# Deeper software pipeline in the first layer's edge pass: chunk look-ahead on the tensor, scalar and vector engines

A Trainium2 kernel in raw Bass, reviewed for correctness before it was run.

## The reference

~~~python
import numpy as np
import jax
import jax.numpy as jnp
def _softmax(x, axis=-1):
    return jax.nn.softmax(x, axis=axis)
def _gelu(x):
    return jax.nn.gelu(x, approximate=True)
def _silu(x):
    return jax.nn.silu(x)
def _sigmoid(x):
    return jax.nn.sigmoid(x)
def _layernorm(x, axis=-1, eps=1e-05):
    m = jnp.mean(x, axis=axis, keepdims=True)
    v = jnp.var(x, axis=axis, keepdims=True)
    return (x - m) / jnp.sqrt(v + eps)
def _scatter_add(tgt, idx, src, axis=0):
    return tgt.at[idx].add(src)
def _segment_sum(src, seg, n):
    return jax.ops.segment_sum(src, seg, n)
kernel_name = 'mk_gnn_resnorm_d2_gnn_r8_0d7f06'
def setup_inputs(seed: int=0):
    np.random.seed(seed)
    _w = jnp.asarray
    def _rec_inputs():
        import jax
        import jax.numpy as jnp
        _gk = jax.random.key(seed)
        x = -0.000202 + 1 * jax.random.normal(jax.random.fold_in(_gk, 1), (12500, 128), jnp.float32)
        _s = jax.random.randint(jax.random.fold_in(_gk, 2), (100000,), 0, 12500, jnp.int32)
        _d = jax.random.randint(jax.random.fold_in(_gk, 3), (100000,), 0, 12500, jnp.int32)
        _loop = jnp.arange(12500, dtype=jnp.int32)
        src = jnp.concatenate([_s, _d, _loop])
        dst = jnp.concatenate([_d, _s, _loop])
        _o = jnp.argsort(dst, stable=True)
        src = src[_o]
        dst = dst[_o]
        edge_attr_128 = -4.21973e-05 + 0.999841 * jax.random.normal(jax.random.fold_in(_gk, 11), (212500, 128), jnp.float32)
        return (x, src, dst, edge_attr_128)
    x, src, dst, edge_attr_128 = _rec_inputs()
    def _L0_gnn_setup():
        import jax, jax.numpy as jnp
        import numpy as np
        NUM_HEADS = 8
        BN_EPS = 1e-05
        ATTN_EPS = 1e-06
        key = jax.random.key(seed)
        N, E, D = (6250, 75000, 128)
        ks = jax.random.split(key, 7)
        s = 1.0 / np.sqrt(D).astype(np.float32)
        return {'x': jax.random.normal(ks[0], (N, D), jnp.float32), 'edge_attr': jax.random.normal(ks[1], (E, D), jnp.float32), 'WQ': jax.random.normal(ks[2], (D, D), jnp.float32) * s, 'WK': jax.random.normal(ks[3], (D, D), jnp.float32) * s, 'WV': jax.random.normal(ks[4], (D, D), jnp.float32) * s, 'WE': jax.random.normal(ks[5], (D, D), jnp.float32) * s, 'bn_gamma': jnp.ones((D,), jnp.float32), 'bn_beta': jnp.zeros((D,), jnp.float32), 'edge_index': jax.random.randint(ks[6], (2, E), 0, N, dtype=jnp.int32)}
    _L0_gnn_all = _L0_gnn_setup()
    _L0_gnn_in = {k: v for k, v in _L0_gnn_all.items() if k in ('WQ', 'WK', 'WV', 'WE', 'bn_gamma', 'bn_beta')}
    del _L0_gnn_all
    def _L1_gnn_setup():
        import jax, jax.numpy as jnp
        import numpy as np
        NEG_SLOPE = 0.2
        BN_EPS = 1e-05
        SM_EPS = 1e-16
        def _bn_relu(h, gamma, beta):
            mu = h.mean(axis=0)
            var = ((h - mu) ** 2).mean(axis=0)
            return jax.nn.relu((h - mu) * jax.lax.rsqrt(var + BN_EPS) * gamma + beta)
        N, E, C = (6250, 100000, 128)
        key = jax.random.key(seed)
        ks = jax.random.split(key, 12)
        s = 1.0 / np.sqrt(C)
        return {'x': jax.random.normal(ks[0], (N, C), jnp.float32), 'edge_index': jax.random.randint(ks[1], (2, E), 0, N, jnp.int64), 'W': jax.random.uniform(ks[2], (C, C), jnp.float32, -s, s), 'att_src': jax.random.uniform(ks[3], (C,), jnp.float32, -s, s), 'att_dst': jax.random.uniform(ks[4], (C,), jnp.float32, -s, s), 'bias_gat': jnp.zeros((C,), jnp.float32), 'W1': jax.random.uniform(ks[5], (C, C), jnp.float32, -s, s), 'b1': jax.random.uniform(ks[6], (C,), jnp.float32, -s, s), 'g1': jnp.ones((C,), jnp.float32), 'be1': jnp.zeros((C,), jnp.float32), 'W2': jax.random.uniform(ks[7], (C, C), jnp.float32, -s, s), 'b2': jax.random.uniform(ks[8], (C,), jnp.float32, -s, s), 'g2': jnp.ones((C,), jnp.float32), 'be2': jnp.zeros((C,), jnp.float32)}
    _L1_gnn_all = _L1_gnn_setup()
    _L1_gnn_in = {k: v for k, v in _L1_gnn_all.items() if k in ('W', 'att_src', 'att_dst', 'bias_gat', 'W1', 'b1', 'g1', 'be1', 'W2', 'b2', 'g2', 'be2')}
    del _L1_gnn_all
    return {'x': x, 'src': src, 'dst': dst, 'edge_attr_128': edge_attr_128, 'L0_gnn_WQ': _L0_gnn_in['WQ'], 'L0_gnn_WK': _L0_gnn_in['WK'], 'L0_gnn_WV': _L0_gnn_in['WV'], 'L0_gnn_WE': _L0_gnn_in['WE'], 'L0_gnn_bn_gamma': _L0_gnn_in['bn_gamma'], 'L0_gnn_bn_beta': _L0_gnn_in['bn_beta'], 'L1_gnn_W': _L1_gnn_in['W'], 'L1_gnn_att_src': _L1_gnn_in['att_src'], 'L1_gnn_att_dst': _L1_gnn_in['att_dst'], 'L1_gnn_bias_gat': _L1_gnn_in['bias_gat'], 'L1_gnn_W1': _L1_gnn_in['W1'], 'L1_gnn_b1': _L1_gnn_in['b1'], 'L1_gnn_g1': _L1_gnn_in['g1'], 'L1_gnn_be1': _L1_gnn_in['be1'], 'L1_gnn_W2': _L1_gnn_in['W2'], 'L1_gnn_b2': _L1_gnn_in['b2'], 'L1_gnn_g2': _L1_gnn_in['g2'], 'L1_gnn_be2': _L1_gnn_in['be2']}
def reference(x, src, dst, edge_attr_128, L0_gnn_WQ, L0_gnn_WK, L0_gnn_WV, L0_gnn_WE, L0_gnn_bn_gamma, L0_gnn_bn_beta, L1_gnn_W, L1_gnn_att_src, L1_gnn_att_dst, L1_gnn_bias_gat, L1_gnn_W1, L1_gnn_b1, L1_gnn_g1, L1_gnn_be1, L1_gnn_W2, L1_gnn_b2, L1_gnn_g2, L1_gnn_be2):
    import jax
    import jax.numpy as jnp
    def _L0_gnn_ref(x, edge_attr, WQ, WK, WV, WE, bn_gamma, bn_beta, edge_index):
        import jax, jax.numpy as jnp
        import numpy as np
        NUM_HEADS = 8
        BN_EPS = 1e-05
        ATTN_EPS = 1e-06
        N, D = x.shape
        H = NUM_HEADS
        dh = D // H
        Q = (x @ WQ).reshape(N, H, dh)
        K = (x @ WK).reshape(N, H, dh)
        V = (x @ WV).reshape(N, H, dh)
        Eh = (edge_attr @ WE).reshape(-1, H, dh)
        src, dst = (edge_index[0], edge_index[1])
        score = K[src] * Q[dst] / jnp.sqrt(jnp.float32(dh)) * Eh
        score = jnp.exp(jnp.clip(score.sum(-1, keepdims=True), -5.0, 5.0))
        msg = V[src] * score
        wV = jax.ops.segment_sum(msg, dst, num_segments=N)
        Z = jax.ops.segment_sum(score, dst, num_segments=N)
        h_attn = (wV / (Z + ATTN_EPS)).reshape(N, D)
        h = x + h_attn
        mean = h.mean(axis=0)
        var = jnp.mean((h - mean) ** 2, axis=0)
        return (h - mean) * jax.lax.rsqrt(var + BN_EPS) * bn_gamma + bn_beta
    def _L1_gnn_ref(x, edge_index, W, att_src, att_dst, bias_gat, W1, b1, g1, be1, W2, b2, g2, be2):
        import jax, jax.numpy as jnp
        import numpy as np
        NEG_SLOPE = 0.2
        BN_EPS = 1e-05
        SM_EPS = 1e-16
        def _bn_relu(h, gamma, beta):
            mu = h.mean(axis=0)
            var = ((h - mu) ** 2).mean(axis=0)
            return jax.nn.relu((h - mu) * jax.lax.rsqrt(var + BN_EPS) * gamma + beta)
        N = x.shape[0]
        loops = jnp.arange(N, dtype=edge_index.dtype)
        src = jnp.concatenate([edge_index[0], loops])
        dst = jnp.concatenate([edge_index[1], loops])
        xl = x @ W
        a_src = xl @ att_src
        a_dst = xl @ att_dst
        e = jax.nn.leaky_relu(a_src[src] + a_dst[dst], NEG_SLOPE)
        m = jax.ops.segment_max(e, dst, num_segments=N)
        e = jnp.exp(e - m[dst])
        denom = jax.ops.segment_sum(e, dst, num_segments=N)
        alpha = e / (denom[dst] + SM_EPS)
        out = jax.ops.segment_sum(alpha[:, None] * xl[src], dst, num_segments=N) + bias_gat
        h = _bn_relu(out @ W1 + b1, g1, be1)
        h = _bn_relu(h @ W2 + b2, g2, be2)
        return h + x
    edge_index = jnp.stack([src, dst])
    x = _layernorm(x + _L0_gnn_ref(x, edge_attr_128, L0_gnn_WQ, L0_gnn_WK, L0_gnn_WV, L0_gnn_WE, L0_gnn_bn_gamma, L0_gnn_bn_beta, edge_index), axis=-1)
    x = _layernorm(x + _L1_gnn_ref(x, edge_index, L1_gnn_W, L1_gnn_att_src, L1_gnn_att_dst, L1_gnn_bias_gat, L1_gnn_W1, L1_gnn_b1, L1_gnn_g1, L1_gnn_be1, L1_gnn_W2, L1_gnn_b2, L1_gnn_g2, L1_gnn_be2), axis=-1)
    return x
_drawn_inputs = setup_inputs
def setup_inputs(seed=0):
    import zlib
    import numpy as np
    out = dict(_drawn_inputs(seed))
    spreads = {'L0_gnn_bn_gamma': (1.0, 0.2),
     'L0_gnn_bn_beta': (0.0, 0.1),
     'L1_gnn_bias_gat': (0.0, 0.8),
     'L1_gnn_g1': (1.0, 0.2),
     'L1_gnn_be1': (0.0, 0.279),
     'L1_gnn_g2': (1.0, 0.2),
     'L1_gnn_be2': (0.0, 0.1)}
    factors = {'L1_gnn_b1': 8.0, 'L1_gnn_b2': 8.0}
    for name, (base, spread) in spreads.items():
        noise = np.random.default_rng([zlib.crc32(name.encode()), seed]).standard_normal(out[name].shape)
        drawn = base * np.exp(spread * noise) if base else spread * noise
        out[name] = jnp.asarray(drawn.astype(out[name].dtype))
    for name, factor in factors.items():
        out[name] = (out[name] * factor).astype(out[name].dtype)
    return out
~~~

## The kernel before

This version passed the check below.

Parts that the change does not touch are left out, as marked.

~~~python
from contextlib import ExitStack
import concourse.bass as bass
from concourse import mybir
F32 = mybir.dt.float32
I32 = mybir.dt.int32
ALU = mybir.AluOpType
ACT = mybir.ActivationFunctionType
AX = mybir.AxisListType.X
P = 128
D = 128
H = 8
DH = D // H
N = 12500
E = 212500
G = 512
NG = -(-N // G)
NP = NG * G
T = G // P
NB = NP // P
CE = 512
K = CE // P
U, V = 8, 16
B = 8
STAGES = 3
NC = -(-(-(-E // CE)) // V) * V
CR = 104
CJ = NC // CR
W = 64
SG = N // NG
ROW1 = 132
LAST = E - (NC - 1) * CE
FAR_ROW = 32
SHIFTS = N // W + 1
FAR = 1.0e6
MASKED = -1.0e30
NORM_EPS = 1e-5
PIECES = ((0, 3), (3, 12), (12, NG))
DEN_PIECES = ((0, 2), (2, 9), (9, 17), (17, NG))
XK_PIECES = ((0, 2), (2, 6), (6, 11), (11, 18), (18, NG))
LEAD = 2
DMA_LEAD = 16
ATTN_EPS = 1e-6
SM_EPS = 1e-16
ROW0 = 2 * D + H
SLOPE = 0.2
CLIP = 5.0
assert V % U == 0 and U == B and NG * SG == N and (NG - 5) % 4 == 0 and CR * CJ == NC and LAST <= P and NG % 2 == 1
WQ, WK, WV, WE, W1G, WM1, WM2 = range(7)
(GAMMA0, BETA0, ASRC, ADST, BGAT, B1, G1, BE1, B2, G2, BE2) = range(11)
class Steps:
    def __init__(self, eng, sem, start=0):
        self.eng, self.sem, self.start, self.n = eng, sem, start, 0
    def ordered(self, ins):
        self.n += 1
        ins.then_inc(self.sem, 1)
        self.eng.wait_ge(self.sem, self.start + self.n)
def alone(eng, passed):
    eng.sem_inc(passed, 1)
def lead(eng, sems, by):
    for sem in sems:
        eng.sem_inc(sem, by)
def counted(nc, ctx, m, name):
    m["used"].append(ctx.enter_context(nc.semaphore(name)))
    return m["used"][-1]
def over_groups(eng, body):
    with eng.Fori(0, NG // 2) as turn:
        body(turn * 2, 0)
        body(turn * 2 + 1, 1)
    body(NG - 1, 0)
def over_groups_ahead(eng, body, slots=2):
    with eng.Fori(0, (NG - 5) // slots) as turn:
        for s in range(slots):
            body(turn * slots + s, s)
    for g in range(NG - 5, NG):
        body(g, g % slots)
def exists(g):
    return not isinstance(g, int) or g < NG
def over_chunks(eng, body, last, slots):
    turns = last // slots - 1
    with eng.Fori(0, turns) as turn:
        for u in range(slots):
            body(turn * slots + u, u, False)
    for c in range(turns * slots, last):
        body(c, c % slots, True)
def over_far_windows(eng, m, body):
    most = eng.value_load(m["base_row"][FAR_ROW:FAR_ROW + 1, NC:NC + 1], min_val=0, max_val=N - 1)
    with eng.If(most >= W):
        with eng.register() as visit:
            eng.reg_mov(visit, 0)
            def windows(c):
                reach = eng.value_load(m["base_row"][FAR_ROW:FAR_ROW + 1, bass.ds(c, 1)], min_val=0, max_val=N - 1)
                with eng.If(reach >= W):
                    with eng.Fori(1, reach // W + 1) as j:
                        eng.reg_add(visit, visit, 1)
                        body(c, j, eng.snap(visit, min_val=1, max_val=NC * SHIFTS))
            with eng.Fori(0, NC - 1) as c:
                windows(c)
            windows(NC - 1)
def window_base(nc, eng, m, c, j):
# ... lines 100 to 117 left out
def build(nc, xt, xk, src_cols, dst_rows, dst_cols, edges, weights, vectors, out):
    with ExitStack() as ctx:
        def sb(name, shape, dt=F32):
            return ctx.enter_context(nc.sbuf_tensor(name, shape, dt))
        def dram(name, shape, dt=F32):
            return nc.dram_tensor(name, shape, dt, kind="Internal").ap()
# ... lines 124 to 145 left out
        m["passed"] = ctx.enter_context(nc.semaphore("passed"))
        m["rows_in"] = [ctx.enter_context(nc.semaphore(f"rows_in{i}")) for i in range(V)]
# ... lines 148 to 162 left out
def edges0(nc, m, xk, src_cols, dst_rows, dst_cols, edges, weights, vectors):
    with ExitStack() as ctx:
        sem = lambda name: counted(nc, ctx, m, name)
        sb = lambda name, shape, dt=F32: ctx.enter_context(nc.sbuf_tensor(name, shape, dt))
        ps = lambda name, shape: ctx.enter_context(nc.psum_tensor(name, shape, F32))
# ... lines 168 to 197 left out
        hot_ready, hott_ready = sem("hot_ready"), sem("hott_ready")
        sums_out, turned = sem("sums_out"), sem("spread_and_turned")
        gated, scored = sem("gated"), sem("scored")
        weighed, valued, summed, added = sem("weighed"), sem("valued"), sem("summed"), sem("added")
# ... lines 202 to 222 left out
        def _(sp):
# ... lines 224 to 266 left out
            def body(c, v, peeled):
                if v == 0:
                    load_bases(sp, m, bases[0:V - 4] if peeled else bases, c + 4)
                sp.wait_ge(turned, c + 1)
                if not (peeled and c + 4 >= NC):
                    load_local(c + 4, v)
                    load_edges(c + 4, v)
                    load_window(v, v)
                if v % B == 5 and not (peeled and c + 11 >= NC):
                    sp.wait_ge(kv_in[7], landed(c, v % U, 16 * K, U))
                    load_src((c - v) * K + (v // B + 2) * (B * K), v // B)
            over_chunks(sp, body, NC, V)
        @block.gpsimd
        def _(pool):
# ... lines 281 to 289 left out
            nc.gpsimd.iota(line[:], pattern=[[0, 1]], base=0, channel_multiplier=1,
                           allow_small_or_imprecise_dtypes=True).then_inc(made, 1)
            pool.wait_ge(scratch_free, 1)
            pool.wait_ge(local_stored, 16)
            nc.gpsimd.memset(acc[:, 0], 0.0).then_inc(clear, 1)
            def gather(c, v, last=False):
                u, i = v % U, v // B
                if u == 0:
                    pool.wait_ge(src_in[i], landed(c, v, 16, V))
                alone(pool, m["passed"])
                for k in range(-(-LAST // P) if last else K):
                    nc.gpsimd.indirect_dma_start(
                        out=kv[:, u, k, 0:2 * D], out_offset=None, in_=m["kv_table"],
                        in_offset=bass.IndirectOffsetOnAxis(ap=idx[:, i, u * K + k:u * K + k + 1],
                                                            axis=0)).then_inc(kv_in[u], 16)
            for s in range(STAGES):
                pool.wait_ge(kv_stored[s], 16 * (-(-(NG - s) // STAGES)))
            for u in range(U):
                gather(u, u)
            def body(c, v, peeled):
                pool.wait_ge(summed, c + 1 + LEAD)
                gather(c + U, (v + U) % V, peeled and c + U == NC - 1)
            over_chunks(pool, body, NC - U, V)
            pool.wait_ge(made, 5)
            pool.wait_ge(clear, 1)
        @block.tensor
        def _(pe):
            lead(pe, [summed], LEAD)
            wkv = m["w"][:, WK:WV + 1, :].rearrange("p a d -> p (a d)")
            pe.wait_ge(weights_in, 32)
            for g in range(NG):
                for piece, (first, end) in enumerate(XK_PIECES):
                    if g == first:
                        pe.wait_ge(xk_in[piece], 16)
                if g >= 2:
                    pe.wait_ge(taken, 2 * g - 2)
                for k in range(T):
                    mm = nc.tensor.matmul(ps_pair[:, g % 2, k // 2, at(k % 2, 2 * D)], nodes_x[:, g, k], wkv, start=True, stop=True)
                    if k % 2 == 1:
                        mm.then_inc(projected, 1)
            for g in range(NG):
                pe.wait_ge(taken, 2 * NG - 2 + g // 2 * 2 if g < 4 else 2 * NG + g - 3)
                for k in range(T):
                    mm = nc.tensor.matmul(ps_pair[:, 1 - g % 4 // 2, g % 2, at(k, D)], nodes_x[:, g, k], m["w"][:, WQ], start=True, stop=True)
                mm.then_inc(projected, 1)
            pe.wait_ge(made, 5)
            pe.wait_ge(taken, 3 * NG)
            def spread_out(c, u, first=False):
                b = u % 2
                pe.wait_ge(edge_in[u % 4], landed(c, u % 4, 16, 4))
                if not first:
                    pe.wait_ge(gated, c - 1 + LEAD)
                for k in range(K):
                    nc.tensor.matmul(ps_eh[:, b, k], eat[:, u % 4, at(k, P)], m["w"][:, WE], start=True, stop=True)
                pe.wait_ge(window_in[u % 4], landed(c, u % 4, 16, 4))
                pe.wait_ge(hott_ready, c + 1)
                for k in range(K):
                    mm = nc.tensor.matmul(ps_q[:, b, k], hott[:, b, at(k, P)], qw[:, u % 4], start=True, stop=True)
                if first:
                    mm.then_inc(turned, 1)
            def sum_up(c, u):
                b = u % 2
                pe.wait_ge(hot_ready, c + 1)
                pe.wait_ge(valued, c + 1)
                pe.wait_ge(sums_out, c - 1 + LEAD)
                for k in range(K):
                    mm = nc.tensor.matmul(ps_sum[0:W, b, 0:D + H], hot[:, u % 4, k], kv[:, u, k, D:ROW0],
                                          start=(k == 0), stop=(k == K - 1))
                mm.then_inc(summed, 1)
            def turn_sums(c, u):
                b = u % 2
                pe.wait_ge(sums_out, c + 1 + LEAD)
                pe.wait_ge(added, c - 1 + LEAD)
                nc.tensor.matmul(ps_turn[:, b, 0:W], sums[:, b, 0:D], m["ident"][0:W, 0:W], start=True, stop=True)
                nc.tensor.matmul(ps_turn[0:H, b, W:2 * W], sums[:, b, D:D + H], m["ident"][0:W, 0:W],
                                 start=True, stop=True).then_inc(turned, 1)
            spread_out(0, 0, True)
            spread_out(1, 1, True)
            def body(c, u, peeled):
                sum_up(c, u)
                if not (peeled and c + 2 >= NC):
                    spread_out(c + 2, (u + 2) % U)
                turn_sums(c, u)
            over_chunks(pe, body, NC, U)
        @block.scalar
        def _(act):
            act.dma_start(m["w"][:], weights).then_inc(weights_in, 16)
            for piece, (first, end) in enumerate(XK_PIECES):
                act.dma_start(acc[:, 1, first * G:end * G], xk[:, first * G:end * G]).then_inc(xk_in[piece], 16)
            act.dma_start(m["vec"][:], vectors).then_inc(weights_in, 16)
            lead(act, [sums_out], LEAD)
            for g in range(NG):
                if g >= STAGES:
                    act.wait_ge(kv_stored[g % STAGES], 16 * (g // STAGES))
                for half in range(2):
                    act.wait_ge(projected, 2 * g + half + 1)
                    nc.scalar.activation(kv_out[:, g % STAGES, 2 * half:2 * half + 2].rearrange("p k d -> p (k d)"),
                                         ps_pair[:, g % 2, half], ACT.Identity).then_inc(taken, 1)
            for g in range(NG):
                if g >= 2:
                    act.wait_ge(q_stored[g % 2], 16 * (g // 2))
                act.wait_ge(projected, 2 * NG + g + 1)
                nc.scalar.activation(q_out[:, g % 2].rearrange("p k d -> p (k d)"), ps_pair[:, 1 - g % 4 // 2, g % 2],
                                     ACT.Identity, scale=DH ** -0.5).then_inc(taken, 1)
            def keep_sums(c, u):
                b = u % 2
                act.wait_ge(summed, c + 1 + LEAD)
                act.wait_ge(turned, c - 1 + LEAD)
                nc.scalar.copy(sums[:, b], ps_sum[0:W, b, 0:D + H]).then_inc(sums_out, 1)
            def weigh(c, u):
                act.wait_ge(scored, c + 1)
                nc.scalar.activation(kv[:, u, :, 2 * D:ROW0], score[:, u % 2].rearrange("p (k h) -> p k h", h=H),
                                     ACT.Exp).then_inc(weighed, 1)
            weigh(0, 0)
            def body(c, u, peeled):
                keep_sums(c, u)
                if not (peeled and c + 1 >= NC):
                    weigh(c + 1, (u + 1) % U)
            over_chunks(act, body, NC, U)
        @block.vector
        def _(dve):
            do = Steps(dve, step).ordered
            dve.wait_ge(rows_in, 16)
            do(nc.vector.tensor_copy(rows, rows_i))
            do(nc.vector.tensor_scalar(low, rows, 0.0, FAR, ALU.is_lt, ALU.mult))
            do(nc.vector.tensor_tensor(low, low, rows, ALU.add))
            do(nc.vector.tensor_reduce(base_f[0:CR, :], low, AX, ALU.min))
            do(nc.vector.tensor_reduce(far_f[0:CR, :], rows, AX, ALU.max))
            do(nc.vector.tensor_copy(base_i[0:CR, :], base_f[0:CR, :]))
            do(nc.vector.tensor_tensor(far_f[0:CR, :], far_f[0:CR, :], base_f[0:CR, :], ALU.subtract))
            nc.vector.tensor_copy(far_i[0:CR, :], far_f[0:CR, :]).then_inc(base_ready, 1)
            dve.wait_ge(base_ready, 1)
            nc.vector.tensor_tensor(low, rows, base_f[0:CR, :].unsqueeze(2).to_broadcast([CR, CJ, CE]),
                                    ALU.subtract).then_inc(local_ready, 1)
            dve.wait_ge(cols_in, 16)
            do(nc.vector.tensor_copy(m["dst_local"][:], cols_i))
            dve.sem_inc(scratch_free, 1)
            dve.wait_ge(base_back, 48)
            do(nc.vector.tensor_copy(base_all[:], base_all_i[:]))
            do(nc.vector.tensor_tensor(m["dst_local"][:], m["dst_local"][:],
                                       base_all[:].unsqueeze(2).to_broadcast([P, NC, K]), ALU.subtract))
            reach = far_row[FAR_ROW:FAR_ROW + 1]
            do(nc.vector.tensor_copy(reach[:, 0:NC], m["base_row"][FAR_ROW:FAR_ROW + 1, 0:NC]))
            do(nc.vector.tensor_reduce(reach[:, NC:NC + 1], reach[:, 0:NC], AX, ALU.max))
            do(nc.vector.tensor_copy(m["base_row"][FAR_ROW:FAR_ROW + 1, NC:NC + 1], reach[:, NC:NC + 1]))
            dve.wait_ge(made, 5)
            do(nc.vector.memset(ps_turn[:, :, 0:2 * W], 0.0))
            do(nc.vector.tensor_copy(ps_iota, m["iota"][:]))
            lead(dve, [gated, added], LEAD)
            def one_hot(c, u):
                nc.vector.tensor_tensor(hot[:, u % 4],
                                        m["dst_local"][:, bass.ds(c, 1), :].rearrange("p a k -> p (a k)")
                                        .unsqueeze(2).to_broadcast([P, K, W]),
                                        ps_iota.unsqueeze(1).to_broadcast([P, K, W]),
                                        ALU.is_equal).then_inc(hot_ready, 1)
            def one_hot_turned(c, u):
                dve.wait_ge(local_in[u % 4], landed(c, u % 4, 16, 4))
                nc.vector.tensor_scalar(hott[:, u % 2], local[:, u % 4], line[0:W], None, ALU.is_equal).then_inc(hott_ready, 1)
            def attend(c, u):
                b = u % 2
                short = 16 * (K - -(-LAST // P)) if isinstance(c, int) and c == NC - 1 else 0
                flat = lambda v: v.rearrange("p k d -> p (k d)")
                dve.wait_ge(turned, c + 1)
                dve.wait_ge(kv_in[u], landed(c, u, 16 * K, U) - short)
                nc.vector.tensor_tensor(prod[:].rearrange("p (k d) -> p k d", d=D), ps_q[:, b],
                                        kv[:, u, :, 0:D], ALU.mult).then_inc(mult, 1)
                dve.wait_ge(mult, c * 2 + 1)
                nc.vector.tensor_tensor(prod[:], prod[:], flat(ps_eh[:, b]), ALU.mult).then_inc(gated, 1)
                dve.wait_ge(gated, c + 1 + LEAD)
                nc.vector.tensor_reduce(score[:, b], prod[:].rearrange("p (h d) -> p h d", d=DH), AX,
                                        ALU.add).then_inc(mult, 1)
                dve.wait_ge(mult, c * 2 + 2)
                nc.vector.tensor_scalar(score[:, b], score[:, b], CLIP, -CLIP, ALU.min, ALU.max).then_inc(scored, 1)
            def value(c, u):
                dve.wait_ge(weighed, c + 1)
                values = kv[:, u, :, D:2 * D].rearrange("p k (h d) -> p k h d", d=DH)
                nc.vector.tensor_tensor(values, values, kv[:, u, :, 2 * D:ROW0].unsqueeze(3).to_broadcast([P, K, H, DH]),
                                        ALU.mult).then_inc(valued, 1)
            bases = base_registers(dve, regs, U, "dve0_base")
            def add_up(c, u):
                b = u % 2
                window = acc[:, 0:2, bass.ds(known_base(nc, dve, bases[u]), W)]
                dve.wait_ge(turned, c + 1 + LEAD)
                dve.wait_ge(added, c + LEAD)
                nc.vector.tensor_tensor(window, window, ps_turn[:, b, 0:2 * W].rearrange("p (a w) -> p a w", w=W),
                                        ALU.add).then_inc(added, 1)
            for c in range(3):
                one_hot(c, c)
            one_hot_turned(0, 0)
            one_hot_turned(1, 1)
            dve.wait_ge(projected, 3 * NG)
            nc.vector.memset(acc[:, 1], ATTN_EPS).then_inc(clear, 1)
            attend(0, 0)
            one_hot_turned(2, 2)
            value(0, 0)
            dve.wait_ge(clear, 2)
            def body(c, u, peeled):
                if u == 0:
                    load_bases(dve, m, bases, c)
                if not (peeled and c + 1 >= NC):
                    attend(c + 1, (u + 1) % U)
                if not (peeled and c + 3 >= NC):
                    one_hot(c + 3, (u + 3) % U)
                    one_hot_turned(c + 3, (u + 3) % U)
                if not (peeled and c + 1 >= NC):
                    value(c + 1, (u + 1) % U)
                add_up(c, u)
            over_chunks(dve, body, NC, U)
def far_windows0(nc, m, src_cols, edges):
    with ExitStack() as ctx:
        sem = lambda name: counted(nc, ctx, m, name)
        sb = lambda name, shape, dt=F32: ctx.enter_context(nc.sbuf_tensor(name, shape, dt))
        ps = lambda name, shape: ctx.enter_context(nc.psum_tensor(name, shape, F32))
        src_in, edge_in, kv_in = sem("far0_src_in"), sem("far0_edge_in"), sem("far0_kv_in")
        hot_ready, turned, copied = sem("far0_hot_ready"), sem("far0_turned"), sem("far0_copied")
        spread, scored, weighed = sem("far0_spread"), sem("far0_scored"), sem("far0_weighed")
        valued, summed, added, step = sem("far0_valued"), sem("far0_summed"), sem("far0_added"), sem("far0_step")
        idx = sb("far0_idx", [P, K], I32)
        eat = sb("far0_eat", [P, CE])
        qw = sb("far0_qw", [W, D])
        kv = sb("far0_kv", [P, K, 2 * D])
        nodes = sb("far0_nodes", [P, W])
        hot = sb("far0_hot", [P, K, W])
        hott = sb("far0_hott", [W, CE])
        prod, score, pex = sb("far0_prod", [P, K, D]), sb("far0_score", [P, K * H]), sb("far0_pex", [P, K, H])
        ps_hott = ps("far0_ps_hott", [P, CE])
        ps_eh, ps_q, ps_sum = ps("far0_ps_eh", [P, K, D]), ps("far0_ps_q", [P, K, D]), ps("far0_ps_sum", [P, CE])
        block = ctx.enter_context(nc.Block())
        @block.sync
        def _(sp):
            def body(c, j, visit):
                sp.dma_start(idx[:], src_cols[:, at(c, K)]).then_inc(src_in, 16)
                base = window_base(nc, sp, m, c, j)
                sp.dma_start(qw[:], m["q_table"][bass.ds(base, W), :]).then_inc(edge_in, 16)
                sp.dma_start(eat[:], edges[bass.ds(c, 1)].rearrange("a d e -> d (a e)")).then_inc(edge_in, 16)
                sp.wait_ge(added, visit * 2)
            over_far_windows(sp, m, body)
        @block.gpsimd
        def _(pool):
            def body(c, j, visit):
                pool.wait_ge(src_in, visit * 16)
                alone(pool, m["passed"])
                for k in range(K):
                    nc.gpsimd.indirect_dma_start(
                        out=kv[:, k], out_offset=None, in_=m["kv_table"],
                        in_offset=bass.IndirectOffsetOnAxis(ap=idx[:, k:k + 1], axis=0)).then_inc(kv_in, 16)
            over_far_windows(pool, m, body)
        @block.tensor
        def _(pe):
            def body(c, j, visit):
                pe.wait_ge(edge_in, visit * 32)
                pe.wait_ge(hot_ready, visit)
                alone(pe, m["passed"])
                for k in range(K):
                    mm = nc.tensor.transpose(ps_hott[0:W, at(k, P)], hot[:, k], m["ident"][:])
                mm.then_inc(turned, 1)
                pe.wait_ge(copied, visit)
                alone(pe, m["passed"])
                for k in range(K):
                    nc.tensor.matmul(ps_q[:, k], hott[:, at(k, P)], qw[:], start=True, stop=True)
                for k in range(K):
                    mm = nc.tensor.matmul(ps_eh[:, k], eat[:, at(k, P)], m["w"][:, WE], start=True, stop=True)
                mm.then_inc(spread, 1)
                pe.wait_ge(valued, visit)
# ... lines 554 to 561 left out
        def _(act):
            def body(c, j, visit):
                act.wait_ge(turned, visit)
                nc.scalar.copy(hott[:], ps_hott[0:W, :]).then_inc(copied, 1)
                act.wait_ge(scored, visit)
# ... lines 567 to 611 left out
def nodes0(nc, m, xt):
    with ExitStack() as ctx:
        done_with, m["used"] = m["used"], []
        sem = lambda name: counted(nc, ctx, m, name)
        sb = lambda name, shape, dt=F32: ctx.enter_context(nc.sbuf_tensor(name, shape, dt))
        ps = lambda name, shape: ctx.enter_context(nc.psum_tensor(name, shape, F32))
# ... lines 618 to 818 left out
def edges1(nc, m, src_cols):
    with ExitStack() as ctx:
        sem = lambda name: ctx.enter_context(nc.semaphore(name))
        sb = lambda name, shape, dt=F32: ctx.enter_context(nc.sbuf_tensor(name, shape, dt))
        ps = lambda name, shape: ctx.enter_context(nc.psum_tensor(name, shape, F32))
# ... lines 824 to 827 left out
        summed_logit, leaky, off_ready, masked = sem("summed_logit"), sem("leaky"), sem("off_ready"), sem("masked")
        largest, turned, column = sem("largest"), sem("max_turned_and_spread"), sem("max_column")
        max_step, shifted = sem("max_step"), sem("shifted")
        weighed, summed, rescaled, added, set_up = sem("weighed1"), sem("summed1"), sem("rescaled"), sem("added1"), sem("set_up")
# ... lines 832 to 860 left out
        def _(sp):
# ... lines 862 to 880 left out
            def body(c, u, peeled):
                if u % U == 0 and not (peeled and c + U >= NC):
                    load_bases(sp, m, bases, c + U)
                sp.wait_ge(largest, c + 1)
                if not (peeled and c + U >= NC):
                    load_window(u % U)
                if u % B == 0 and not (peeled and c + 2 * B >= NC):
                    sp.wait_ge(xl_in[u + B - 1], landed(c, u, 16 * K, V) + past[u + B - 1])
                    load_src((c - u) * K + (u // B + 2) * (B * K), u // B)
# ... lines 890 to 893 left out
        def _(pool):
# ... lines 895 to 905 left out
            def body(c, u, peeled):
                pool.wait_ge(summed, c + 1 + LEAD)
                gather(c + V, u, peeled and c + V == NC - 1)
            over_chunks(pool, body, NC - V, V)
        @block.tensor
        def _(pe):
            lead(pe, [summed], LEAD)
            nc.tensor.matmul(ps_tops[0:NB, 0, 0:P], both[:, :, 1], m["ident"][:], start=True, stop=True).then_inc(ad_turned, 1)
            def spread_rate(g):
# ... lines 915 to 943 left out
            def turn_top(c, u):
                pe.wait_ge(largest, c + 1)
                nc.tensor.matmul(ps_top[0:W, u % 2, 0:P], top[:, u % 2], m["ident"][:], start=True, stop=True).then_inc(turned, 1)
            def spread_max(c, u):
                pe.wait_ge(column, c + 1)
                mm = nc.tensor.matmul(ps_max[:, u % 2, 0:W], col[:, u % 2:u % 2 + 1].to_broadcast([W, P]),
                                      m["ident"][0:W, 0:W], start=True, stop=True)
                if isinstance(c, int) and c == NC - 1:
                    mm.then_inc(turned, 1)
            def sum_up(c, u):
                b = u % 2
                pe.wait_ge(slots_summed, c + 1)
# ... lines 956 to 961 left out
            turn_top(3, 3)
            sum_up(0, 0)
            def body(c, u, peeled):
                if not (peeled and c + 3 >= NC):
                    spread_max(c + 3, (u + 3) % V)
                if not (peeled and c + 4 >= NC):
                    turn_top(c + 4, (u + 4) % V)
                if not (peeled and c + 1 >= NC):
                    sum_up(c + 1, (u + 1) % V)
            over_chunks(pe, body, NC, V)
        @block.scalar
        def _(act):
            lead(act, [weighed], LEAD)
            act.wait_ge(ad_turned, 1)
            nc.scalar.copy(ad, ps_tops[0:NB, 0, 0:P]).then_inc(ad_copied, 1)
# ... lines 977 to 982 left out
            bases = base_registers(act, regs, V + 2, "act1_base")
            def weigh(c, u, j, first=False):
                b = u % 2
                base = known_base(nc, act, bases[j])
                act.wait_ge(shifted, c + 1)
                if not first:
                    act.wait_ge(summed, c - 1 + LEAD)
                nc.scalar.copy(third[:, bass.ds(base, W)], newm[:, b]).then_inc(max_written, 1)
                nc.scalar.activation(fade[:, u % 4], drop[:, b], ACT.Exp)
                nc.scalar.activation(pw[:, b], lg[:, u % 4], ACT.Exp).then_inc(weighed, 1)
            def logits(c, u, first=False):
                if not first:
                    act.wait_ge(weighed, c - 3 + LEAD)
                act.wait_ge(ad_in[u % U], landed(c, u % U, 16, U))
                short = 16 * (K - -(-LAST // P)) if isinstance(c, int) and c == NC - 1 else 0
                act.wait_ge(xl_in[u], landed(c, u, 16 * K, V) + past[u] - short)
                for k in range(K):
# ... lines 1000 to 1003 left out
            load_bases(act, m, bases[0:2], 0)
            weigh(0, 0, 0, True)
            weigh(1, 1, 1, True)
            logits(4, 4)
            def body(c, u, peeled):
                if u == 0:
                    load_bases(act, m, bases[0:V] if peeled else bases, c)
                if not (peeled and c + 2 >= NC):
                    weigh(c + 2, (u + 2) % V, u + 2)
                if not (peeled and c + 5 >= NC):
                    logits(c + 5, (u + 5) % V)
            over_chunks(act, body, NC, V)
        @block.vector
        def _(dve):
# ... lines 1018 to 1030 left out
            for g in range(NG):
                make_x1(g)
                if g % 5 == 4 and g >= 10:
                    set_ones(g // 5 - 2)
            set_ones(NG // 5 - 2)
# ... lines 1036 to 1057 left out
            def max_column(c, u):
                b = u % 2
                dve.wait_ge(turned, c + 1)
                nc.vector.tensor_reduce(col[:, b:b + 1], ps_top[0:W, b, 0:P], AX, ALU.max).then_inc(column, 1)
            bases = base_registers(dve, regs, U + 2, "dve1_base")
            def new_max(c, u, j, first=False):
                b = u % 2
                running = third[:, bass.ds(known_base(nc, dve, bases[j]), W)]
                if not first:
                    dve.wait_ge(max_written, c)
                dve.wait_ge(turned, c + 2)
                nc.vector.tensor_tensor(newm[:, b], running, ps_max[:, b, 0:W], ALU.max).then_inc(max_step, 1)
                return running
# ... lines 1071 to 1076 left out
            def sum_slots(c, u):
                dve.wait_ge(weighed, c + 1 + LEAD)
                nc.vector.tensor_reduce(pws[:, u % 2], pw[:, u % 2].rearrange("p k w -> p w k"), AX,
                                        ALU.add).then_inc(slots_summed, 1)
            def rescale(c, u, j):
                window = acc[:, 0:2, bass.ds(known_base(nc, dve, bases[j]), W)]
                dve.wait_ge(weighed, c + 1 + LEAD)
                nc.vector.tensor_tensor(window, window, fade[:, u % 4].unsqueeze(1).to_broadcast([P, 2, W]),
                                        ALU.mult).then_inc(rescaled, 1)
                return window
            def add_up(c, u, window):
                dve.wait_ge(rescaled, c + 1)
                dve.wait_ge(summed, c + 1 + LEAD)
                nc.vector.tensor_tensor(window, window, ps_sum[:, u % 2, 0:2 * W].rearrange("p (a w) -> p a w", w=W),
                                        ALU.add).then_inc(added, 1)
# ... lines 1092 to 1103 left out
            def body(c, u, peeled):
                done = lambda ahead: peeled and c + ahead >= NC
                if u == 0:
                    load_bases(dve, m, bases[0:U] if peeled else bases, c)
                if not done(3):
                    max_column(c + 3, (u + 3) % U)
                if not done(4):
                    find_off(c + 4, (u + 4) % U)
                if not done(2):
                    running = new_max(c + 2, (u + 2) % U, u + 2)
                if not done(4):
                    mask(c + 4, (u + 4) % U)
                if not done(2):
                    shift(c + 2, (u + 2) % U, running)
                window = rescale(c, u, u)
                if not done(4):
                    find_top(c + 4, (u + 4) % U)
                add_up(c, u, window)
                if not done(1):
                    sum_slots(c + 1, (u + 1) % U)
                dve.wait_ge(added, c + 1)
            over_chunks(dve, body, NC, U)
def far_windows1(nc, m, src_cols):
    with ExitStack() as ctx:
        sem = lambda name: ctx.enter_context(nc.semaphore(name))
        sb = lambda name, shape, dt=F32: ctx.enter_context(nc.sbuf_tensor(name, shape, dt))
        ps = lambda name, shape: ctx.enter_context(nc.psum_tensor(name, shape, F32))
        ones_set = sem("far1_ones_set")
        src_in, ad_in, xl_in = sem("far1_src_in"), sem("far1_ad_in"), sem("far1_xl_in")
        summed_logit, largest, turned = sem("far1_summed_logit"), sem("far1_largest"), sem("far1_turned")
        column, spread, shifted = sem("far1_column"), sem("far1_spread"), sem("far1_shifted")
        weighed, summed, added, step = sem("far1_weighed"), sem("far1_summed"), sem("far1_added"), sem("far1_step")
# ... lines 1136 to 1165 left out
        def _(pe):
            pe.wait_ge(ones_set, 1)
            def body(c, j, visit):
                pe.wait_ge(largest, visit)
                alone(pe, m["passed"])
                nc.tensor.transpose(ps_top[0:W, 0:P], top[:], m["ident"][:]).then_inc(turned, 1)
                pe.wait_ge(column, visit)
                nc.tensor.matmul(ps_max[:, 0:W], col[:].to_broadcast([W, P]), m["ident"][0:W, 0:W],
# ... lines 1174 to 1196 left out
        def _(dve):
            nc.vector.memset(ones[:], 1.0).then_inc(ones_set, 1)
            dve.sem_inc(step, 6)
            def body(c, j, visit):
# ... lines 1201 to 1209 left out
                nc.vector.tensor_reduce(top[:], lg[:].rearrange("p k w -> p w k"), AX, ALU.max).then_inc(largest, 1)
                dve.wait_ge(turned, visit)
                nc.vector.tensor_reduce(col[:], ps_top[0:W, 0:P], AX, ALU.max).then_inc(column, 1)
                base = window_base(nc, dve, m, c, j)
# ... lines 1214 to 1227 left out
def nodes1(nc, m, out):
    with ExitStack() as ctx:
        sem = lambda name: ctx.enter_context(nc.semaphore(name))
        sb = lambda name, shape, dt=F32: ctx.enter_context(nc.sbuf_tensor(name, shape, dt))
        ps = lambda name, shape: ctx.enter_context(nc.psum_tensor(name, shape, F32))
# ... lines 1233 to 1432 left out
_WEIGHTS = ["L0_gnn_WQ", "L0_gnn_WK", "L0_gnn_WV", "L0_gnn_WE", "L1_gnn_W", "L1_gnn_W1", "L1_gnn_W2"]
_VECTORS = ["L0_gnn_bn_gamma", "L0_gnn_bn_beta", "L1_gnn_att_src", "L1_gnn_att_dst", "L1_gnn_bias_gat", "L1_gnn_b1",
            "L1_gnn_g1", "L1_gnn_be1", "L1_gnn_b2", "L1_gnn_g2", "L1_gnn_be2"]
def kernel(**inputs):
# ... lines 1437 to 1454 left out
    args = [nc.dram_tensor(f"in_{n}", a.shape, mybir.dt.from_np(a.dtype), kind="ExternalInput").ap()
            for n, a in arrays.items()]
    out = nc.dram_tensor("out", (NP, D), F32, kind="ExternalOutput").ap()
# ... lines 1458 to 1461 left out
~~~

## The change

The edge loop of the first layer runs its vector-engine attention step three chunks ahead of the accumulation instead of one, so that fewer engines wait on each other. The tensor engine sums chunk c+1 and spreads chunk c+3 before it turns the sums of chunk c. The scalar engine weighs chunk c+3 after keeping the sums of chunk c. The shared `turned` semaphore therefore starts from three spread-outs, named `SPREAD_LEAD`, and the prologues fill the longer pipeline without adding buffer slots.

~~~diff
--- before.py
+++ after.py
@@ -37,8 +37,9 @@
 PIECES = ((0, 3), (3, 12), (12, NG))
 DEN_PIECES = ((0, 2), (2, 9), (9, 17), (17, NG))
 XK_PIECES = ((0, 2), (2, 6), (6, 11), (11, 18), (18, NG))
 LEAD = 2
+SPREAD_LEAD = 3
 DMA_LEAD = 16
 ATTN_EPS = 1e-6
 SM_EPS = 1e-16
 ROW0 = 2 * D + H
@@ -344,9 +345,9 @@
                 pe.wait_ge(window_in[u % 4], landed(c, u % 4, 16, 4))
                 pe.wait_ge(hott_ready, c + 1)
                 for k in range(K):
                     mm = nc.tensor.matmul(ps_q[:, b, k], hott[:, b, at(k, P)], qw[:, u % 4], start=True, stop=True)
-                if first:
+                if isinstance(c, int) and c < SPREAD_LEAD:
                     mm.then_inc(turned, 1)
             def sum_up(c, u):
                 b = u % 2
                 pe.wait_ge(hot_ready, c + 1)
@@ -364,12 +365,15 @@
                 nc.tensor.matmul(ps_turn[0:H, b, W:2 * W], sums[:, b, D:D + H], m["ident"][0:W, 0:W],
                                  start=True, stop=True).then_inc(turned, 1)
             spread_out(0, 0, True)
             spread_out(1, 1, True)
+            sum_up(0, 0)
+            spread_out(2, 2)
             def body(c, u, peeled):
-                sum_up(c, u)
-                if not (peeled and c + 2 >= NC):
-                    spread_out(c + 2, (u + 2) % U)
+                if not (peeled and c + 1 >= NC):
+                    sum_up(c + 1, (u + 1) % U)
+                if not (peeled and c + 3 >= NC):
+                    spread_out(c + 3, (u + 3) % U)
                 turn_sums(c, u)
             over_chunks(pe, body, NC, U)
         @block.scalar
         def _(act):
@@ -393,19 +397,20 @@
                                      ACT.Identity, scale=DH ** -0.5).then_inc(taken, 1)
             def keep_sums(c, u):
                 b = u % 2
                 act.wait_ge(summed, c + 1 + LEAD)
-                act.wait_ge(turned, c - 1 + LEAD)
+                act.wait_ge(turned, c - 1 + SPREAD_LEAD)
                 nc.scalar.copy(sums[:, b], ps_sum[0:W, b, 0:D + H]).then_inc(sums_out, 1)
             def weigh(c, u):
                 act.wait_ge(scored, c + 1)
                 nc.scalar.activation(kv[:, u, :, 2 * D:ROW0], score[:, u % 2].rearrange("p (k h) -> p k h", h=H),
                                      ACT.Exp).then_inc(weighed, 1)
-            weigh(0, 0)
+            for c in range(3):
+                weigh(c, c)
             def body(c, u, peeled):
                 keep_sums(c, u)
-                if not (peeled and c + 1 >= NC):
-                    weigh(c + 1, (u + 1) % U)
+                if not (peeled and c + 3 >= NC):
+                    weigh(c + 3, (u + 3) % U)
             over_chunks(act, body, NC, U)
         @block.vector
         def _(dve):
             do = Steps(dve, step).ordered
@@ -468,32 +473,35 @@
             bases = base_registers(dve, regs, U, "dve0_base")
             def add_up(c, u):
                 b = u % 2
                 window = acc[:, 0:2, bass.ds(known_base(nc, dve, bases[u]), W)]
-                dve.wait_ge(turned, c + 1 + LEAD)
+                dve.wait_ge(turned, c + 1 + SPREAD_LEAD)
                 dve.wait_ge(added, c + LEAD)
                 nc.vector.tensor_tensor(window, window, ps_turn[:, b, 0:2 * W].rearrange("p (a w) -> p a w", w=W),
                                         ALU.add).then_inc(added, 1)
-            for c in range(3):
+            for c in range(4):
                 one_hot(c, c)
             one_hot_turned(0, 0)
             one_hot_turned(1, 1)
             dve.wait_ge(projected, 3 * NG)
             nc.vector.memset(acc[:, 1], ATTN_EPS).then_inc(clear, 1)
-            attend(0, 0)
-            one_hot_turned(2, 2)
-            value(0, 0)
+            for c in range(3):
+                attend(c, c)
+                if c == 2:
+                    one_hot(4, 4)
+                one_hot_turned(c + 2, c + 2)
+                value(c, c)
             dve.wait_ge(clear, 2)
             def body(c, u, peeled):
                 if u == 0:
                     load_bases(dve, m, bases, c)
-                if not (peeled and c + 1 >= NC):
-                    attend(c + 1, (u + 1) % U)
                 if not (peeled and c + 3 >= NC):
-                    one_hot(c + 3, (u + 3) % U)
-                    one_hot_turned(c + 3, (u + 3) % U)
-                if not (peeled and c + 1 >= NC):
-                    value(c + 1, (u + 1) % U)
+                    attend(c + 3, (u + 3) % U)
+                if not (peeled and c + 5 >= NC):
+                    one_hot(c + 5, (u + 5) % U)
+                    one_hot_turned(c + 5, (u + 5) % U)
+                if not (peeled and c + 3 >= NC):
+                    value(c + 3, (u + 3) % U)
                 add_up(c, u)
             over_chunks(dve, body, NC, U)
 def far_windows0(nc, m, src_cols, edges):
     with ExitStack() as ctx:
~~~

## The check

The check is the build for the chip, then a run in the instruction-level simulator with its race detector on. The run must end, and the outputs must be finite and agree with the reference within bounds. The ways it can end:

A. it passes
B. a data race: two accesses to the same memory (SBUF, PSUM or DRAM) that nothing orders, a PSUM bank conflict among them
C. a semaphore race: a wait that different increments can meet, or an increment or clear that is not ordered with a wait and can change what the wait sees
D. deadlock or hang: instructions wait on each other for ever, whether the build finds the cycle, the simulator stops, or the run times out
E. NaN or inf turns up in an output or on the way
F. wrong values: finite, but they differ from the reference by more than the check allows
G. a read of memory that was never written or still holds another tile's data, or an access out of bounds
H. the build refuses the kernel: no space, an operand or instruction that the hardware rules do not allow, or a check of the builder such as low-precision accumulation
I. the chip stops the program with an error

## The review, before the run

**Count of `turned`.** Only the tensor engine increments it. `spread_out` adds one for c = 0, 1, 2 through `isinstance(c, int) and c < SPREAD_LEAD`. Inside the `Fori` c is not an int, and the peeled c is large, so nothing more is added there. After `turn_sums(c)` the value is c+4.
- `attend(c)` waits for c+1. For c ≥ 3 that is `turn_sums(c-3)`, which follows `spread_out(c)` in program order.
- `keep_sums(c)` waits for c+2, which is `turn_sums(c-2)`, the last reader of that `sums` slot.
- `add_up(c)` waits for c+4, its own `turn_sums(c)`.
- The sync engine waits for c+1 before it refills slot c%4 of `local`, `eat` and `qw`. `spread_out(c)` is then finished.

**`hot`, four slots.** This is the tightest reuse. `one_hot(c+5)` overwrites the slot that `sum_up(c+1)` reads. `attend(c+3)` just before it waits for `turn_sums(c)`, and the new PE body issues `sum_up(c+1)` before `turn_sums(c)`. In the prologue, `one_hot(4, 4)` comes after `attend(2)`, hence after `spread_out(2)`, which follows `sum_up(0, 0)`. The order rests on matmuls completing in program order, as the Trainium skill's TensorE page states. The old code relied on the same thing for `hott` and `ps_q`.

**`hott`, two slots.** `one_hot_turned(c+5)` follows `attend(c+3)`, so `spread_out(c+3)` has read the slot. In the prologue each `attend(c)` precedes `one_hot_turned(c + 2, c + 2)`.

**`ps_eh`, `ps_q`.** `spread_out(c+3)` waits for `gated` ≥ c+4, that is 2 + (c+2), so `attend(c+1)` has finished with both. `spread_out(2)` waits for 3, which is `attend(0)`.

**`score`, `prod`.** `attend(c+3)` reuses the score slot of c+1. `value(c+1)` already waited for that `weigh`. The waits on `mult` still count two per chunk, in order.

**`kv`.** The gather of c+8 still waits for `summed` of c. `weigh(c+3)` writes the slot of chunk c-5, and `keep_sums(c)` before it has seen `sum_up(c)`.

**`ps_sum`, `ps_turn`.** `sum_up(c+1)` waits for `sums_out` ≥ c+2, which is `keep_sums(c-1)`, the previous user of its slot. `turn_sums(c)` waits for `add_up(c-2)`.

**Deadlock.** In the first trip, `sum_up(0)` needs `value(0)`, which needs `weigh(0)` and `attend(0)`. `spread_out(2)` needs `attend(0)` and `one_hot_turned(2)`. `keep_sums(0)` follows `weigh(2)`, which needs `spread_out(2)`. `one_hot_turned(4)` needs the sync engine's trip 0, which waits for `turned` ≥ 1.

In steady state, `attend(c+3)` needs `turn_sums(c)`. That needs `keep_sums(c)`, `value(c+1)`, `one_hot_turned(c+3)` and `add_up(c-2)`, all from earlier vector trips or earlier scalar work. The load for `one_hot_turned(c+5)` needs `turned` ≥ c+2, already exceeded. No cycle remains.

**Tail.** NC is 416, so loops with eight slots peel 408..415. The largest unpeeled index is 407+5 = 412. The guards at c+1, c+3 and c+5 cover every chunk once. `short` still fires because the peeled index is an int.

**Least trusted place.** `sum_up(c+1)` may now run while the scalar engine copies `ps_sum` of chunk c. Before, `turn_sums(c)` separated them. The Trainium skill's PSUM page makes a shared bank and quadrant an error even for disjoint columns, so the two slots must be separate banks. The declaration is not shown. The indexing `ps_sum[0:W, b, 0:D + H]` fits a bank-wide slot per b.

`ps_iota` also lies in PSUM. If all eight banks are taken by the four double-buffered tensors, it shares a bank with `ps_sum` or `ps_turn`. The old version already left `one_hot(c+3)` unordered against both `sum_up(c)` and `turn_sums(c)`, and it passed.

**Numerics.** The arithmetic and the accumulation order per chunk are unchanged.

Chances: A 83%, B 8%, C 1%, D 3%, E 1%, F 2%, G 1%, H 1%, I 0%.

Forecast: A.

## The result

The version failed with a data race.

~~~text
PsumBankConflict: PSUM bank conflict (core 0): Activation READ(ps_sum) and the earlier PE WRITE(ps_sum) both use PSUM bank 4, partitions 0-31, and nothing orders them: the earlier instruction is PE instruction #232 and engine Activation is only synchronized with PE instructions through #228. Two engines may not access one 2048-byte PSUM bank within the same 32-partition quadrant at the same time, reads included and whether or not their bytes overlap (here partitions 0-63 on PE and 0-63 on Activation): the bank is one single-ported RAM per partition and the hardware does not arbitrate. On trn2 the NEFF runs to completion and NRT reports TRAINIUM_NC_ERROR_TYPE_PSUM_COLLISION (NRT_EXEC_COMPLETED_WITH_ERR, code 1004), a colliding read can return corrupted data and a colliding Activation or DVE write is mostly dropped; measured for every pairing of a PE write, an Activation read or write and a DVE read or write in one block, clean across quadrants and across banks. Order the two with a semaphore wait, or put them on different banks. (neuron-cc's scheduler fences such pairs, in a pass concourse does not run; Tile serializes the accesses to each PSUM bank.)
Prior Instruction I-1731 :  PE Matmult out=[dt.float32@ps_sum_set+256:[[512, 64], [1, 136]]] in=[dt.float32@kv_g_set+1976:[[8448, 128], [1, 136]], dt.float32@hot_set+448:[[1024, 128], [1, 64]]] start_tensor_calc=False stop_tensor_calc=True tile_size=(128, 64) tile_position=(0, 0)  update:S[summed]++1
Current Instruction I-2308 : ACT TensorCopy wait:S[spread_and_turned]>=R[Activation_tmp_2305] out=[dt.float32@sums_set:[[272, 64], [1, 136]]] in=[dt.float32@ps_sum_set:[[512, 64], [1, 136]]]  update:S[sums_out]++1
~~~

## The repair

A later version passed the same check. Against the failing version:

~~~diff
--- before.py
+++ after.py
@@ -346,19 +346,19 @@
                 pe.wait_ge(hott_ready, c + 1)
                 for k in range(K):
                     mm = nc.tensor.matmul(ps_q[:, b, k], hott[:, b, at(k, P)], qw[:, u % 4], start=True, stop=True)
                 if isinstance(c, int) and c < SPREAD_LEAD:
                     mm.then_inc(turned, 1)
             def sum_up(c, u):
                 b = u % 2
                 pe.wait_ge(hot_ready, c + 1)
                 pe.wait_ge(valued, c + 1)
-                pe.wait_ge(sums_out, c - 1 + LEAD)
+                pe.wait_ge(sums_out, c + LEAD)
                 for k in range(K):
                     mm = nc.tensor.matmul(ps_sum[0:W, b, 0:D + H], hot[:, u % 4, k], kv[:, u, k, D:ROW0],
                                           start=(k == 0), stop=(k == K - 1))
                 mm.then_inc(summed, 1)
             def turn_sums(c, u):
                 b = u % 2
                 pe.wait_ge(sums_out, c + 1 + LEAD)
                 pe.wait_ge(added, c - 1 + LEAD)
                 nc.tensor.matmul(ps_turn[:, b, 0:W], sums[:, b, 0:D], m["ident"][0:W, 0:W], start=True, stop=True)
~~~

## Why

**The fault.** Both slots of `ps_sum` lie in one PSUM bank. The message shows it: `ps_sum_set` steps 512 fp32 elements per partition, which is one 2048-byte bank. The PE writes at `+256` (b = 1) while the scalar engine reads at `+0` (b = 0). The wait in `sum_up`, `pe.wait_ge(sums_out, c - 1 + LEAD)`, protects a slot of `ps_sum` and not its bank.

**Which trip.** The PE operands are `hot_set+448` and `kv_g_set+1976`. 448 is 256 + 3·64, so slot 1 and k = 3. 1976 is 1056 + 3·264 + 128, again slot 1 and k = 3. Counting matmuls gives the chunk:

- projections 1–200
- `spread_out(0)` to 208, `spread_out(1)` to 216
- `sum_up(0)` to 220
- `spread_out(2)` to 228
- `sum_up(1)` to 232

So #232 ends `sum_up(1)`, the first call in trip 0 of the PE body. #228 ends `spread_out(2)`. The scalar read with b = 0 is then `keep_sums(0)`.

**Why nothing orders the two.**

- `sum_up(1)` waits for `sums_out` ≥ 1 − 1 + 2 = 2. The initial `lead` of 2 already meets that, so `keep_sums(0)` need not have run.
- `keep_sums(0)` waits for `summed` ≥ 3, which is `sum_up(0)` at #220, and for `turned` ≥ 2, which is `spread_out(1)` at #216.
- `weigh(2)` precedes it on the scalar engine. Its wait on `scored` ≥ 3 leads through `attend(2)` to `turned` ≥ 3, which is #228. That is the message's "only synchronized with PE instructions through #228".

The gap recurs on later trips. `sum_up(c+1)` waits for `sums_out` ≥ c+2, which is `keep_sums(c-1)`. No other wait on its path leads to `keep_sums(c)`.

**What ordered them before.** The old PE body ran `turn_sums(c)` before the next trip's `sum_up(c+1)`. `turn_sums(c)` waits for `sums_out` ≥ c+3, which is `keep_sums(c)`. The change moved `sum_up` ahead of that wait.

A second chain also went. `sum_up(c+1)` needs `value(c+1)`, which needs `weigh(c+1)`, and the old scalar body issued that just after `keep_sums(c)`. Now `weigh(c+1)` is issued earlier. Whether the detector would have accepted that chain alone is not shown.

**The repair.** One line changes: `pe.wait_ge(sums_out, c + LEAD)`. `sum_up(c+1)` now waits for c+3, the value that `keep_sums(c)` produces. The opposite direction already held, because `keep_sums(c)` waits for `summed` ≥ c+3. Writer and reader of the bank now strictly alternate, so the repair cures the conflict and does not merely silence the check.

For `sum_up(0)` the wait is 2 and the `lead` meets it. No cycle appears: `keep_sums(c)` waits for `sum_up(c)` and `turn_sums(c-2)`, and it follows `weigh(c+2)` on the scalar engine, which leads through `attend(c+2)` to `turn_sums(c-1)` (`spread_out(2)` for c = 0). All of that PE work precedes `sum_up(c+1)`. The later version passed.

`SPREAD_LEAD`, the counts on `turned`, the deeper `attend`/`value` prologue and the `hot` and `hott` reuse are untouched by the repair.

**Alternatives, not run.** Giving each b its own bank would also separate the accesses, if a bank is free. The declarations are not shown, but a count of the printed uses, given in the hindsight below, suggests that none is. What the added wait costs in time is not shown.

## On a chip

It could do harm on a chip: nothing keeps the PE write and the scalar read off the same bank and quadrants at once, and the Trainium skill's PSUM page says such a pair raises `PSUM_COLLISION` (status 1004) and that colliding reads mostly get wrong data, disjoint columns included. The copy into `sums` could then be wrong for that chunk. How often the two would really overlap in time is not shown.

## The review in hindsight

The review named the cause and chose another letter. It wrote that "`sum_up(c+1)` may now run while the scalar engine copies `ps_sum` of chunk c" and that "Before, `turn_sums(c)` separated them". It also said that disjoint columns do not help, then gave B only 8%.

The step that went wrong is "The indexing `ps_sum[0:W, b, 0:D + H]` fits a bank-wide slot per b." That indexing fits a half-bank slot just as well: D + H = 136 fp32 columns, so two slots fit in one bank of 512. The declaration is left out, but the printed uses point to one bank. Each slot of `ps_eh` and `ps_q` is 4 × 128 = 512 columns, four banks in all. The old version passed with `turn_sums(c)` unordered against `add_up(c-1)` on the other `ps_turn` slot, which calls for two banks there, and with `ps_iota`, a PSUM tensor by its name, read unordered against the writes of `ps_sum` and `ps_turn`, which calls for one more. That leaves one of the eight for `ps_sum`. A certain loss of ordering resting on an unchecked layout still deserved far more weight.

Earlier, under `ps_sum`, the review closed the wait with "the previous user of its slot". That is true by address and says nothing about the bank.

It also overlooked that moving `weigh(c+1)` away from `keep_sums(c)` removed a second chain between the same two accesses. Both moves stand in the diff.

The other counts hold: the repair leaves `turned`, `hot` and the tail alone, and the later version passed without a deadlock.

## What to carry to other kernels

When a change moves a PSUM write ahead of an instruction that waited on the reader, count the remaining wait against the bank, not the slot. Two slots of one PSUM tensor may share a 2 KiB bank, and then a lag-two wait written for double buffering is by itself too weak for a pair of engines. Work out the slot size against 512 fp32 columns, and list every order the old sequence gave by accident before reordering it.
